# Reordering of the prologue streams on GpSimd, Scalar and Vector (context rounding, weight splitting, second layernorm's low part)

A Trainium2 kernel in raw Bass, reviewed for correctness before it was run.

## The reference

~~~python
import numpy as np
import jax
import jax.numpy as jnp
def _softmax(x, axis=-1):
    return jax.nn.softmax(x, axis=axis)
def _gelu(x):
    return jax.nn.gelu(x, approximate=True)
def _silu(x):
    return jax.nn.silu(x)
def _sigmoid(x):
    return jax.nn.sigmoid(x)
def _layernorm(x, axis=-1, eps=1e-05):
    m = jnp.mean(x, axis=axis, keepdims=True)
    v = jnp.var(x, axis=axis, keepdims=True)
    return (x - m) / jnp.sqrt(v + eps)
def _scatter_add(tgt, idx, src, axis=0):
    return tgt.at[idx].add(src)
def _segment_sum(src, seg, n):
    return jax.ops.segment_sum(src, seg, n)
kernel_name = 'mk_xattn_ffn_d1_seqx_r4_e16d03'
def setup_inputs(seed: int=0):
    np.random.seed(seed)
    _w = jnp.asarray
    def _rec_inputs():
        import jax
        import jax.numpy as jnp
        _rk = jax.random.key(seed)
        x = -7.109e-05 + 0.9999 * jax.random.normal(jax.random.fold_in(_rk, 1), (4, 512, 512), jnp.float32)
        _lenS = 512 - jax.random.randint(jax.random.fold_in(_rk, 7), (4,), 0, max(1, 512 // 4) + 1, jnp.int32)
        _lenS2 = 512 - jax.random.randint(jax.random.fold_in(_rk, 8), (4,), 0, max(1, 512 // 4) + 1, jnp.int32)
        _ctx_2048P = jax.random.normal(jax.random.fold_in(_rk, 11), (4, 16, 512), jnp.float32)
        _ctx_2048c = jax.random.dirichlet(jax.random.fold_in(_rk, 511), 0.3 * jnp.ones((16,), jnp.float32), (4, 512))
        _ctx_2048t = jnp.einsum('bsk,bkd->bsd', _ctx_2048c, _ctx_2048P)
        _ctx_2048t = _ctx_2048t * jax.lax.rsqrt(jnp.mean(jnp.square(_ctx_2048t)) + 1e-12) * 0.953939
        ctx_2048 = -3.05549e-07 + 0.0199987 * (_ctx_2048t + 0.3 * jax.random.normal(jax.random.fold_in(_rk, 611), (4, 512, 512), jnp.float32))
        return (x, ctx_2048)
    x, ctx_2048 = _rec_inputs()
    def _L0_xattn_setup():
        import jax, jax.numpy as jnp
        import numpy as np
        FP8_MAX = 448.0
        ACT_EPS = 0.0001
        W_EPS = 1e-06
        BLK = 128
        def quant_dequant_act_1x128(x):
            E, M, K = x.shape
            xb = x.reshape(E, M, K // BLK, BLK)
            amax = jnp.max(jnp.abs(xb), axis=-1, keepdims=True)
            safe = jnp.maximum(amax, ACT_EPS)
            q = (xb * (FP8_MAX / safe)).astype(jnp.float8_e4m3fn)
            return (q.astype(jnp.float32) * (safe / FP8_MAX)).reshape(E, M, K)
        def quant_dequant_weight_128x128(w):
            E, N, K = w.shape
            wb = w.reshape(E, N // BLK, BLK, K // BLK, BLK)
            amax = jnp.max(jnp.abs(wb), axis=(2, 4), keepdims=True)
            safe = jnp.maximum(amax, W_EPS)
            q = (wb * (FP8_MAX / safe)).astype(jnp.float8_e4m3fn)
            return (q.astype(jnp.float32) * (safe / FP8_MAX)).reshape(E, N, K)
        key = jax.random.key(seed)
        kx, kw = jax.random.split(key)
        E, M, K, N = (8, 1024, 512, 512)
        x = jax.random.normal(kx, (E, M, K), dtype=jnp.float32)
        weight = jax.random.normal(kw, (E, N, K), dtype=jnp.float32) * 0.02
        return {'x': x, 'weight': weight}
    _L0_xattn_all = _L0_xattn_setup()
    _L0_xattn_in = {k: v for k, v in _L0_xattn_all.items() if k in ()}
    del _L0_xattn_all
    def _L0_ffn_setup():
        import jax, jax.numpy as jnp
        import numpy as np
        H = 512
        I = 256
        K = 8
        E = 128
        TOPK = 4
        EPS = 1e-08
        key = jax.random.key(seed)
        ks = jax.random.split(key, 10)
        s = 0.02
        return {'x': jax.random.normal(ks[0], (4, 512, H), jnp.float32), 'w_router': jax.random.normal(ks[1], (H, E), jnp.float32) * s, 'w_gate': jax.random.normal(ks[2], (H, K * I), jnp.float32) * s, 'w_up': jax.random.normal(ks[3], (H, K * I), jnp.float32) * s, 'w_down': jax.random.normal(ks[4], (I, H), jnp.float32) * s, 'amplitudes': jax.random.normal(ks[5], (E, K, 2), jnp.float32) * 0.1, 'expert_scale': jnp.ones((E,), jnp.float32), 'shared_w_gate': jax.random.normal(ks[6], (H, 2 * I), jnp.float32) * s, 'shared_w_up': jax.random.normal(ks[7], (H, 2 * I), jnp.float32) * s, 'shared_w_down': jax.random.normal(ks[8], (2 * I, H), jnp.float32) * s}
    _L0_ffn_all = _L0_ffn_setup()
    _L0_ffn_in = {k: v for k, v in _L0_ffn_all.items() if k in ('w_router', 'w_gate', 'w_up', 'w_down', 'amplitudes', 'expert_scale', 'shared_w_gate', 'shared_w_up', 'shared_w_down')}
    del _L0_ffn_all
    return {'x': x, 'ctx_2048': ctx_2048, 'L0_ffn_w_router': _L0_ffn_in['w_router'], 'L0_ffn_w_gate': _L0_ffn_in['w_gate'], 'L0_ffn_w_up': _L0_ffn_in['w_up'], 'L0_ffn_w_down': _L0_ffn_in['w_down'], 'L0_ffn_amplitudes': _L0_ffn_in['amplitudes'], 'L0_ffn_expert_scale': _L0_ffn_in['expert_scale'], 'L0_ffn_shared_w_gate': _L0_ffn_in['shared_w_gate'], 'L0_ffn_shared_w_up': _L0_ffn_in['shared_w_up'], 'L0_ffn_shared_w_down': _L0_ffn_in['shared_w_down']}
def reference(x, ctx_2048, L0_ffn_w_router, L0_ffn_w_gate, L0_ffn_w_up, L0_ffn_w_down, L0_ffn_amplitudes, L0_ffn_expert_scale, L0_ffn_shared_w_gate, L0_ffn_shared_w_up, L0_ffn_shared_w_down):
    import jax
    import jax.numpy as jnp
    def _L0_xattn_ref(x, weight):
        import jax, jax.numpy as jnp
        import numpy as np
        FP8_MAX = 448.0
        ACT_EPS = 0.0001
        W_EPS = 1e-06
        BLK = 128
        def quant_dequant_act_1x128(x):
            E, M, K = x.shape
            xb = x.reshape(E, M, K // BLK, BLK)
            amax = jnp.max(jnp.abs(xb), axis=-1, keepdims=True)
            safe = jnp.maximum(amax, ACT_EPS)
            q = (xb * (FP8_MAX / safe)).astype(jnp.float8_e4m3fn)
            return (q.astype(jnp.float32) * (safe / FP8_MAX)).reshape(E, M, K)
        def quant_dequant_weight_128x128(w):
            E, N, K = w.shape
            wb = w.reshape(E, N // BLK, BLK, K // BLK, BLK)
            amax = jnp.max(jnp.abs(wb), axis=(2, 4), keepdims=True)
            safe = jnp.maximum(amax, W_EPS)
            q = (wb * (FP8_MAX / safe)).astype(jnp.float8_e4m3fn)
            return (q.astype(jnp.float32) * (safe / FP8_MAX)).reshape(E, N, K)
        xq = quant_dequant_act_1x128(x)
        wq = quant_dequant_weight_128x128(weight)
        return jnp.einsum('emk,enk->emn', xq, wq)
    def _L0_ffn_ref(x, w_router, w_gate, w_up, w_down, amplitudes, expert_scale, shared_w_gate, shared_w_up, shared_w_down):
        import jax, jax.numpy as jnp
        import numpy as np
        H = 512
        I = 256
        K = 8
        E = 128
        TOPK = 4
        EPS = 1e-08
        B, S, _ = x.shape
        T = B * S
        xt = x.reshape(T, H)
        probs = jax.nn.softmax(xt @ w_router, axis=-1)
        topk_p, topk_idx = jax.lax.top_k(probs, TOPK)
        topk_w = topk_p / (jnp.sum(topk_p, axis=-1, keepdims=True) + EPS)
        gate = (xt @ w_gate).reshape(T, K, I)
        up = (xt @ w_up).reshape(T, K, I)
        basis = jax.nn.silu(gate) * up
        p = amplitudes[..., 0] ** 2 + amplitudes[..., 1] ** 2
        mix = p / (jnp.sum(p, axis=-1, keepdims=True) + EPS)
        mix_sel = mix[topk_idx]
        mixed = jnp.einsum('tek,tki->tei', mix_sel, basis)
        down = jnp.einsum('tei,ih->teh', mixed, w_down)
        coeff = topk_w * expert_scale[topk_idx]
        out = jnp.einsum('teh,te->th', down, coeff)
        shared = jax.nn.silu(xt @ shared_w_gate) * (xt @ shared_w_up) @ shared_w_down
        out = out + shared
        return out.reshape(B, S, H)
    x = x + _L0_xattn_ref(_layernorm(x, axis=-1), ctx_2048)
    x = x + _L0_ffn_ref(_layernorm(x, axis=-1), L0_ffn_w_router, L0_ffn_w_gate, L0_ffn_w_up, L0_ffn_w_down, L0_ffn_amplitudes, L0_ffn_expert_scale, L0_ffn_shared_w_gate, L0_ffn_shared_w_up, L0_ffn_shared_w_down)
    return x
_drawn_inputs = setup_inputs
def setup_inputs(seed=0):
    import zlib
    import numpy as np
    out = dict(_drawn_inputs(seed))
    spreads = {'L0_ffn_expert_scale': (1.0, 0.6)}
    factors = {'L0_ffn_w_router': 8.0,
     'L0_ffn_w_gate': 4.639,
     'L0_ffn_w_up': 4.542,
     'L0_ffn_w_down': 4.53,
     'L0_ffn_amplitudes': 8.0,
     'L0_ffn_shared_w_gate': 2.759,
     'L0_ffn_shared_w_up': 2.702,
     'L0_ffn_shared_w_down': 2.705}
    for name, (base, spread) in spreads.items():
        noise = np.random.default_rng([zlib.crc32(name.encode()), seed]).standard_normal(out[name].shape)
        drawn = base * np.exp(spread * noise) if base else spread * noise
        out[name] = jnp.asarray(drawn.astype(out[name].dtype))
    for name, factor in factors.items():
        out[name] = (out[name] * factor).astype(out[name].dtype)
    return out
~~~

## The kernel before

This version passed the check below.

Parts that the change does not touch are left out, as marked.

~~~python
from contextlib import ExitStack
import concourse.bass as bass
from concourse import mybir
ALU = mybir.AluOpType
ACT = mybir.ActivationFunctionType
AX = mybir.AxisListType
F32 = mybir.dt.float32
F16 = mybir.dt.float16
BF16 = mybir.dt.bfloat16
U32 = mybir.dt.uint32
I32 = mybir.dt.int32
ABSMAX = bass.bass_isa.ReduceOp.absmax
P = 128
EXPONENT = 0x7F800000
FP8_MAX = 448.0
FP8_TINY = 2.0 ** -6
ROUND = 1.5 * 2.0 ** 20
ACT_EPS = 1e-4
W_EPS = 1e-6
LN_EPS = 1e-5
TOP_EPS = 1e-8
LN_GAIN = 2.0 ** 10
TO_2_14 = 2.0 ** -14
SMALLEST = 1e-30
# ... lines 25 to 39 left out
def build(nc, x, ctx, w_router, w_gate, w_up, w_down, amplitudes, expert_scale,
          s_gate, s_up, s_down, out):
    B, S, D = x.shape
    E = w_router.shape[1]
    I = w_down.shape[0]
    K = w_gate.shape[1] // I
    TOPK = 4
    KC = D // P
    NB = S // P
    TILES = B * NB
    CW = 512
    KPC = CW // I
    PAIRS = K // KPC
    IS = s_gate.shape[1]
    HW = I + IS
    HC = HW // P
    CHUNKS = 2 + 2 * (PAIRS + 1)
    DOWN = CHUNKS - 1
    GROUPS = [(0, 1)] + [(n, min(n + 2, CHUNKS)) for n in range(1, CHUNKS, 2)]
    assert IS == CW and D == CW and E == P and NB == 4
    STEPS = TILES // NB
    def slot_of(n):
        return {1: 0, 2: 1, 3: 2, 4: 3, 5: 4, 6: 0, 7: 1, 8: 2, 9: 4, 10: 0, DOWN: 3}[n]
    def slot_before(n):
        return max([m for m in range(1, n) if slot_of(m) == slot_of(n)], default=None)
# ... lines 65 to 69 left out
    with ExitStack() as stack:
        def sb(name, shape, dt=F32):
            return stack.enter_context(nc.sbuf_tensor(name, shape, dt))
        def sem(name):
            return stack.enter_context(nc.semaphore(name))
# ... lines 75 to 162 left out
        def bank(name):
            return stack.enter_context(nc.psum_tensor(name, [P, 512], F32))
# ... lines 165 to 199 left out
        CTX_STEPS, CTX_MASKS, CTX_ROUNDS = 4, 2, 2
        STAT_STEPS, RSTD_STEPS, XQ_STEPS, ATT_STEPS, LN_STEPS = 4, 2, 11, 16, 5
        TOP_STEPS, HID_STEPS, W_STEPS, MIX_STEPS, MIX_ACC = 12, 6, 4, 6, 8
# ... lines 203 to 219 left out
        def w_part(h, n):
            if n == 0:
                return wr[h][:].rearrange("p c w -> p (c w)")
            if n == DOWN:
                return wd[h][:].rearrange("p c w -> p (c w)")
            return wgu[h][:, n - 1].rearrange("p c w -> p (c w)")
        def w_staged(n):
            width = KC * E if n == 0 else HC * D if n == DOWN else KC * CW
            return y_out[:, 1, :] if n == 0 else stage[slot_of(n)][:, 0:width]
        def wait_scale(eng, n):
# ... lines 230 to 233 left out
        def wait_staged(eng, n):
            if n == 0:
                eng.wait_ge(router_in, 16)
            else:
                eng.wait_ge(stage_in[slot_of(n)], 16 * slot_uses(n) + (16 if n == DOWN else 0))
        block = stack.enter_context(nc.Block())
        @block.sync
        def _(sp):
# ... lines 242 to 245 left out
                             ).then_inc(ctx_loaded[k], 16)
            def load_x(t, j):
                if not isinstance(t, int) or t >= 2:
                    sp.wait_ge(att_step, ATT_STEPS * (t - 2) + NB)
                sp.dma_start(x_in[:, j % 2, :], x_t[bass.ds(t * P, P), :]).then_inc(x_loaded[j % 2], 16)
            def load_chunk(n):
                if n == 0:
                    sp.dma_start(y_out[:, 1, :].rearrange("p (c w) -> p c w", c=KC),
                                 w_router.rearrange("(c p) w -> p c w", p=P)).then_inc(router_in, 16)
                    return
                if slot_before(n):
                    wait_ready(sp, slot_before(n))
                elif slot_of(n) == 4:
                    sp.wait_ge(ctx_round, CTX_ROUNDS * NB)
                slot = stage[slot_of(n)]
                def put(dst0, src):
                    kc = src.shape[0] // P
                    w = src.shape[1]
                    sp.dma_start(slot[:, dst0:dst0 + kc * w].rearrange("p (c w) -> p c w", c=kc),
                                 src.rearrange("(c p) w -> p c w", p=P)).then_inc(stage_in[slot_of(n)], 16)
                if n == DOWN:
                    put(0, w_down)
                    put(I // P * D, s_down)
                else:
                    src = (s_gate, s_up) if n <= 2 else (w_gate, w_up)
                    col = 0 if n <= 2 else (n - 3) // 2 * CW
                    put(0, src[(n - 1) % 2][:, col:col + CW])
            def store(s, j):
                sp.wait_ge(down_read, s + 2)
                sp.dma_start(out_t[bass.ds(s * P, P), :], y_out[:, j % 2, :]).then_inc(stored[j % 2], 16)
            sp.sem_inc(stored[0], 16)
            sp.sem_inc(stored[1], 16)
            load_ctx(0, 0)
            load_x(0, 0)
            for j in range(1, NB):
                load_ctx(0, j)
            load_chunk(0)
            sp.dma_start(amp[:], amplitudes).then_inc(small_in, 16)
            sp.dma_start(escale[:], expert_scale.rearrange("(e o) -> e o", o=1)).then_inc(small_in, 16)
            load_chunk(1)
            load_chunk(2)
            load_x(1, 1)
            load_chunk(3)
            load_chunk(4)
            for n in (5, 6, 7, 8, DOWN, 9, 10):
                load_chunk(n)
                if n == 5:
                    load_x(2, 2)
            def step(b, j, ctxs, front, ahead):
                for k in ctxs:
                    load_ctx(b + 1, k)
                if ahead:
                    load_x(b * NB + (j + 2), j)
                store(b * NB + (j - 1), j - 1)
            wait_ready(sp, 9)
            by_round(sp, step)
            store(TILES - 1, TILES - 1)
            sp.wait_ge(stored[0], 16 * (TILES // 2) + 16)
            sp.wait_ge(stored[1], 16 * (TILES // 2) + 16)
        @block.gpsimd
        def _(pool):
            nc.gpsimd.memset(minus_half[:], -0.5).then_inc(made, 1)
            nc.gpsimd.iota(iota_i[:], [[1, P]], base=0, channel_multiplier=0).then_inc(made, 1)
            nc.gpsimd.memset(ident32[:], 0.0).then_inc(made, 1)
            pool.wait_ge(made, 3)
            nc.gpsimd.affine_select(out=ident32[:], in_=ident32[:], compare_op=ALU.not_equal, fill=1.0,
                                    base=0, pattern=[[-1, P]], channel_multiplier=1).then_inc(made, 1)
            def reduce_ctx(c, k):
                pool.wait_ge(ctx_maxed, c + 1)
                settle(pool, passed_pool)
                nc.gpsimd.partition_all_reduce(ctx_all[:, k], ctx_max[:, k], P, ABSMAX
                                               ).then_inc(ctx_reduced, 1)
            def scale_ctx(c, k):
                pool.wait_ge(ctx_step, CTX_STEPS * (c + 1))
                c4 = lambda a: a.rearrange("p (c n) -> p c n", c=KC)
                nc.gpsimd.tensor_tensor(c4(ctx_in[:, k]), c4(ctx_in[:, k]),
                                        ctx_mul[:, k].unsqueeze(2).to_broadcast([P, KC, P]), ALU.mult
                                        ).then_inc(ctx_scaled, 1)
            def round_ctx(c, k):
                ch = Chain(pool, ctx_round, CTX_ROUNDS, c)
                pool.wait_ge(ctx_mask, CTX_MASKS * (c + 1))
                ch.did(nc.gpsimd.tensor_tensor(ctx_in[:, k], ctx_in[:, k], ctx_m[:, k % 2], ALU.add))
                ch.sync()
                if not isinstance(c, int) or c >= 2:
                    pool.wait_ge(ctx_turned, c - 1)
                ch.did(nc.gpsimd.tensor_tensor(ctx_q[:, k % 2], ctx_in[:, k], ctx_m[:, k % 2], ALU.subtract))
                ch.end()
            def reduce_w(g):
                one = slice(*GROUPS[g])
                pool.wait_ge(w_summed, GROUPS[g][1])
                nc.gpsimd.partition_all_reduce(w_all[:, one], w_max[:, one], P, ABSMAX).then_inc(w_reduced, 1)
            def rstd_of(t):
                pool.wait_ge(stat_step, STAT_STEPS * (t + 1))
                nc.gpsimd.tensor_tensor(rstd[:], var[:], minus_half[:], ALU.pow).then_inc(rstd_done, 1)
            def rstd2_of(t):
                ch = Chain(pool, rstd2_done, RSTD_STEPS, t)
                pool.wait_ge(ln_step, LN_STEPS * t + 4)
                ch.did(nc.gpsimd.tensor_tensor(gain2[:], var2[:], minus_half[:], ALU.pow))
                ch.sync()
                ch.did(nc.gpsimd.tensor_tensor(shift2[:], neg_mean2[:], gain2[:], ALU.mult))
                ch.end()
            reduce_ctx(0, 0)
            rstd_of(0)
            reduce_ctx(1, 1)
            reduce_ctx(2, 2)
            round_ctx(0, 0)
            reduce_ctx(3, 3)
            reduce_w(0)
            round_ctx(1, 1)
            round_ctx(2, 2)
            reduce_w(1)
            round_ctx(3, 3)
            reduce_w(2)
            rstd2_of(0)
            rstd_of(1)
            reduce_w(3)
            rstd_of(2)
            reduce_w(4)
            rstd2_of(1)
            for g in range(5, len(GROUPS)):
                reduce_w(g)
            def step(b, j, ctxs, front, ahead):
                s = b * NB + j
                for k in ctxs:
                    reduce_ctx((b + 1) * NB + k, k)
                if ahead:
                    rstd_of(s + 2)
                if front:
                    rstd2_of(s + 1)
                for k in ctxs:
                    scale_ctx((b + 1) * NB + k, k)
                for k in ctxs:
                    round_ctx((b + 1) * NB + k, k)
            by_round(pool, step)
        @block.scalar
        def _(act):
            def sum_w(n):
                wait_staged(act, n)
                nc.scalar.activation(w_part(0, n).bitcast(BF16), w_staged(n), ACT.Abs,
                                     accum_out=w_max[:, n:n + 1]).then_inc(w_summed, 1)
            def scale_ctx(c, k):
                act.wait_ge(ctx_step, CTX_STEPS * (c + 1))
                for kc in range(KC):
                    part = ctx_in[:, k, kc * P:(kc + 1) * P]
                    ins = nc.scalar.activation(part, part, ACT.Copy, scale=ctx_mul[:, k, kc:kc + 1])
                ins.then_inc(ctx_scaled, 1)
            def split_w(n):
                wait_scale(act, n)
                dst = w_part(0, n)
                nc.scalar.activation(dst, w_staged(n), ACT.Copy, scale=w_scale[:, n:n + 1]
                                     ).then_inc(w_hi_done, 1)
            def keep_ctx(b, j):
                act.wait_ge(ctx_turned, b * NB + (j + 1))
                nc.scalar.copy(ctx_qT[:, b, :, j * P:(j + 1) * P] if isinstance(b, int) else
                               ctx_qT[:, bass.ds(b, 1), :, j * P:(j + 1) * P].rearrange("p o c n -> p (o c) n"),
                               turned[0].bitcast(BF16)[:, 0:KC * P].rearrange("p (c n) -> p c n", c=KC)
                               ).then_inc(ctx_kept, 1)
            def norm1(t, j):
                act.wait_ge(rstd_done, t + 1)
                wait_at(act, xq_step, XQ_STEPS * (t - 1) + 7 if not isinstance(t, int) or t else 0)
                nc.scalar.activation(y[:], x_in[:, j % 2, :], ACT.Identity, bias=neg_mean[:]).then_inc(y_done, 1)
                act.wait_ge(y_done, 2 * t + 1)
                nc.scalar.activation(y[:], y[:], ACT.Copy, scale=rstd[:]).then_inc(y_done, 1)
            def keep_x(t):
                act.wait_ge(x_turned, t + 1)
                wait_at(act, att_full, KC * t)
                nc.scalar.copy(x_qT[:].rearrange("p c n -> p (c n)"), turned[1].bitcast(BF16)[:, 0:KC * P]
                               ).then_inc(x_kept, 1)
            def norm2(t, j):
                act.wait_ge(rstd2_done, RSTD_STEPS * (t + 1))
                wait_at(act, ln_step, LN_STEPS * t)
                nc.scalar.activation(y2[:], x2[:, j % 2, :], ACT.Identity, bias=shift2[:], scale=gain2[:]
                                     ).then_inc(y2_done, 1)
                wait_at(act, z_turned, 2 * t)
                nc.scalar.activation(z[0][:], x2[:, j % 2, :], ACT.Identity, bias=shift2[:], scale=gain2[:]
                                     ).then_inc(z_hi_done, 1)
            def keep_z(t, j):
                for h in range(2):
                    act.wait_ge(z_turned, 2 * t + (h + 1))
                    nc.scalar.copy(zT[h][:, j % 2].rearrange("p c n -> p (c n)"), turned[h][:, 0:KC * P]
                                   ).then_inc(z_kept, 1)
            def exps(t):
                nc.scalar.preload_act_table(ACT.Exp)
                act.wait_ge(top_step, TOP_STEPS * t + 5)
                nc.scalar.activation(prob[:], logit[:], ACT.Exp, bias=neg_max[:], accum_out=prob_sum[:]
                                     ).then_inc(exp_done, 1)
                nc.scalar.preload_act_table(ACT.Silu)
            def keep_weight(t):
                act.wait_ge(weight_turned, t + 1)
                wait_at(act, coef_full, t)
                nc.scalar.copy(weightT[:], odd_ps[:, 0:P]).then_inc(weightT_kept, 1)
            def silus(t, j, p):
                k, par = use(t, p), parity(j, p)
                act.wait_ge(gate_full, k + 1)
                wait_at(act, pair_read, k)
                n = chunk(p)
                nc.scalar.activation(silu[:, par, :], gate_ps[par][:], ACT.Silu, scale=w_back[:, n:n + 1]
                                     ).then_inc(silu_done, 1)
            def h_hi(s, j):
                act.wait_ge(hid_step, HID_STEPS * s + 5)
                nc.scalar.activation(hs[0][:], hid[:, j % 2, :], ACT.Copy, scale=hid_scale[:]
                                     ).then_inc(h_hi_done, 1)
            def keep_h(s):
                for h in range(2):
                    act.wait_ge(h_turned, 2 * s + (h + 1))
                    nc.scalar.copy(hT[h][:].rearrange("p c n -> p (c n)"), turned[h][:, 0:HW]
                                   ).then_inc(h_kept, 1)
            norm1(0, 0)
            sum_w(0)
            scale_ctx(2, 2)
            sum_w(1)
            scale_ctx(3, 3)
            keep_ctx(0, 0)
            keep_ctx(0, 1)
            split_w(0)
            sum_w(2)
            keep_ctx(0, 2)
            keep_x(0)
            split_w(1)
            keep_ctx(0, 3)
            sum_w(3)
            split_w(2)
            sum_w(4)
            norm2(0, 0)
            norm1(1, 1)
            split_w(3)
            keep_z(0, 0)
            split_w(4)
            exps(0)
            sum_w(5)
            silus(0, 0, -1)
            sum_w(6)
            def step(b, j, ctxs, front, ahead):
                s, t = b * NB + j, b * NB + (j + 1)
                keep_weight(s)
                if front:
                    keep_x(t)
                    for k in turned_ctxs(b, j):
                        keep_ctx(b + 1, k)
                silus(s, j, 0)
                if ahead:
                    norm1(s + 2, j)
                silus(s, j, 1)
                if front:
                    norm2(t, j + 1)
                silus(s, j, 2)
                if front:
                    keep_z(t, j + 1)
                silus(s, j, 3)
                h_hi(s, j)
                if front:
                    silus(t, j + 1, -1)
                keep_h(s)
                if front:
                    exps(t)
            keep_weight(0)
            keep_x(1)
            split_w(5)
            sum_w(7)
            norm1(2, 0)
            split_w(6)
            sum_w(8)
            norm2(1, 1)
            silus(0, 0, 0)
            split_w(7)
            sum_w(9)
            split_w(8)
            sum_w(10)
            keep_z(1, 1)
            silus(0, 0, 1)
            split_w(9)
            sum_w(DOWN)
            split_w(10)
            silus(0, 0, 2)
            silus(0, 0, 3)
            split_w(DOWN)
            h_hi(0, 0)
            silus(1, 1, -1)
            keep_h(0)
            exps(1)
            by_round(act, step)
        @block.tensor
        def _(pe):
            HI_LO = ((0, 0), (0, 1), (1, 0))
            def turn_ctx(c, k):
                pe.wait_ge(ctx_round, CTX_ROUNDS * (c + 1))
                wait_at(pe, ctx_kept, c)
                ps = turned[0].bitcast(BF16)
                for kc in range(KC):
                    mm = nc.tensor.transpose(ps[:, kc * P:(kc + 1) * P], ctx_q[:, k % 2, kc * P:(kc + 1) * P], identb[:])
                mm.then_inc(ctx_turned, 1)
            def turn_x(t):
                pe.wait_ge(xq_step, XQ_STEPS * (t + 1))
                ps = turned[1].bitcast(BF16)
                for kc in range(KC):
                    mm = nc.tensor.transpose(ps[:, kc * P:(kc + 1) * P], x_q[:, kc * P:(kc + 1) * P], identb[:])
                mm.then_inc(x_turned, 1)
            def attend(t, b, kc):
                if kc == 0:
                    pe.wait_ge(x_kept, t + 1)
                    pe.wait_ge(ctx_kept, (b + 1) * NB)
                    wait_at(pe, down_read, t)
                elif kc == 1:
                    wait_at(pe, coef_done, t)
                else:
                    pe.wait_ge(att_step, ATT_STEPS * t + (kc - 1) * NB)
                ps = (even_ps, odd_ps)[kc % 2]
                rhs = (ctx_qT[:, b, kc, :] if isinstance(b, int) else
                       ctx_qT[:, bass.ds(b, 1), kc, :].rearrange("p o n -> p (o n)"))
                nc.tensor.matmul(ps[:], x_qT[:, kc, :], rhs, start=True, stop=True).then_inc(att_full, 1)
            def turn_z(t, *parts):
                for h in parts:
                    if h == 0:
                        pe.wait_ge(z_hi_done, t + 1)
                    else:
                        pe.wait_ge(ln_step, LN_STEPS * (t + 1))
                    for kc in range(KC):
                        mm = nc.tensor.transpose(turned[h][:, kc * P:(kc + 1) * P],
                                                 z[h][:, kc * P:(kc + 1) * P], ident16[:])
                    mm.then_inc(z_turned, 1)
            def route(t, j):
                pe.wait_ge(z_kept, 2 * (t + 1))
                if isinstance(t, int) and t == 0:
                    wait_ready(pe, 0)
                pe.wait_ge(att_step, ATT_STEPS * (t + 1))
                n = 0
                for kc in range(KC):
                    for a, w in HI_LO:
                        mm = nc.tensor.matmul(odd_ps[:, 0:E], zT[a][:, j % 2, kc, :], wr[w][:, kc, :],
                                              start=(n == 0), stop=(n == 3 * KC - 1))
                        n += 1
                mm.then_inc(logit_full, 1)
            def pair(t, j, p, between={}):
                k, par, n = use(t, p), parity(j, p), chunk(p)
                if 0 in between:
                    between[0]()
                wait_at(pe, pair_read, k)
                for i, (ps, full) in enumerate(((gate_ps[par], gate_full), (up_ps[par], up_full))):
                    if isinstance(t, int) and t == 0:
                        wait_ready(pe, n + i)
                    m = 0
                    for kc in range(KC):
                        if i + kc > 0 and KC * i + kc in between:
                            between[KC * i + kc]()
                        for a, w in HI_LO:
                            mm = nc.tensor.matmul(ps[:], zT[a][:, j % 2, kc, :], wgu[w][:, n - 1 + i, kc, :],
                                                  start=(m == 0), stop=(m == 3 * KC - 1))
                            m += 1
                    mm.then_inc(full, 1)
            def turn_h(s, h):
                if h == 0:
                    pe.wait_ge(h_hi_done, s + 1)
                else:
                    pe.wait_ge(hid_step, HID_STEPS * (s + 1))
                for hc in range(HC):
                    mm = nc.tensor.transpose(turned[h][:, hc * P:(hc + 1) * P],
                                             hs[h][:, hc * P:(hc + 1) * P], ident16[:])
                mm.then_inc(h_turned, 1)
            def turn_weight(t):
                pe.wait_ge(top_step, TOP_STEPS * (t + 1) - 2)
                nc.tensor.transpose(odd_ps[:, 0:P], weight[:], ident32[:]).then_inc(weight_turned, 1)
            def coefs(t):
                pe.wait_ge(weightT_kept, t + 1)
                if isinstance(t, int) and t == 0:
                    pe.wait_ge(mix_step, MIX_STEPS)
                nc.tensor.matmul(odd_ps[:, 0:K], weightT[:], mix[:], start=True, stop=True
                                 ).then_inc(coef_full, 1)
            def down(s):
                if isinstance(s, int) and s == 0:
                    wait_ready(pe, DOWN)
                n = 0
                for a, w in ((0, 0), (0, 1), (1, 0)):
                    if w == 0:
                        pe.wait_ge(h_kept, 2 * s + (a + 1))
                    for hc in range(HC):
                        mm = nc.tensor.matmul(even_ps[:], hT[a][:, hc, :], wd[w][:, hc, :],
                                              start=(n == 0), stop=(n == 3 * HC - 1))
                        n += 1
                mm.then_inc(down_full, 1)
            pe.wait_ge(consts, 3)
            for c in range(NB - 1):
                turn_ctx(c, c)
            turn_x(0)
            turn_ctx(NB - 1, NB - 1)
            for kc in range(KC):
                attend(0, 0, kc)
# ... lines 632 to 660 left out
        def _(dve):
# ... lines 662 to 752 left out
            def stats2(t, j):
# ... lines 754 to 762 left out
                return ch
            def z_lo(ch, t):
                dve.wait_ge(y2_done, t + 1)
                dve.wait_ge(z_hi_done, t + 1)
# ... lines 767 to 815 left out
                    dve.wait_ge(pair_read, k + 2)
                    nc.vector.tensor_reduce(shared_top[:, 0:1], hid[:, j % 2, I:HW], AX.X, ALU.max,
                                            apply_absolute_value=True).then_inc(shared_max, 1)
                    return
                dve.wait_ge(pair_read, k + 2)
                dve.wait_ge(coef_done, t + 1)
                mixed = hid[:, j % 2, 0:I]
                for i in range(KPC):
                    kk = p * KPC + i
                    part = basis[:, i * I:(i + 1) * I]
                    if kk == 0:
                        ins = nc.vector.tensor_scalar(mixed, part, coef[:, 0:1], None, ALU.mult)
                    else:
                        dve.wait_ge(mix_acc, MIX_ACC * t + kk)
                        ins = nc.vector.scalar_tensor_tensor(mixed, part, coef[:, kk:kk + 1], mixed,
                                                             ALU.mult, ALU.add)
                    ins.then_inc(mix_acc, 1)
            def scale_h(s, j):
                ch = Chain(dve, hid_step, HID_STEPS, s)
                dve.wait_ge(mix_acc, MIX_ACC * (s + 1))
                dve.wait_ge(shared_max, s + 1)
                ch.did(nc.vector.tensor_scalar(hid_max[:, 0:1], shared_top[:], SMALLEST, None, ALU.max))
                ch.did(nc.vector.tensor_reduce(hid_max[:, 1:2], hid[:, j % 2, 0:I], AX.X, ALU.max,
                                               apply_absolute_value=True))
                ch.sync()
                ch.did(nc.vector.tensor_scalar(hid_tmp[:], hid_max[:, 1:2], hid_max[:, 0:1], TO_2_14,
                                               ALU.max, ALU.mult))
                ch.sync()
                ch.did(nc.vector.tensor_scalar(hid_unscale[:].bitcast(U32), hid_tmp[:].bitcast(U32),
                                               EXPONENT, None, ALU.bitwise_and))
                ch.sync()
                ch.did(nc.vector.reciprocal(hid_scale[:], hid_unscale[:]))
                return ch
            def split_h(ch, s, j):
                dve.wait_ge(h_hi_done, s + 1)
                ch.sync()
                ch.did(nc.vector.scalar_tensor_tensor(hs[1][:], hid[:, j % 2, :], hid_scale[:], hs[0][:],
                                                      ALU.mult, ALU.subtract))
                ch.end()
            def finish(s, j):
                nc.vector.tensor_tensor(out_scale[:], hid_unscale[:], w_unscale[:, DOWN:DOWN + 1], ALU.mult
                                        ).then_inc(out_scaled, 1)
                dve.wait_ge(down_full, s + 1)
                dve.wait_ge(out_scaled, s + 1)
                dve.wait_ge(stored[j % 2], (s - j % 2) * 8 + 16)
                nc.vector.scalar_tensor_tensor(y_out[:, j % 2, :], even_ps[:], out_scale[:], x2[:, j % 2, :],
                                               ALU.mult, ALU.add).then_inc(down_read, 1)
            def scale_w(g):
                ch = Chain(dve, w_step, W_STEPS, g)
                one = slice(*GROUPS[g])
                dve.wait_ge(w_reduced, g + 1)
                ch.did(nc.vector.tensor_scalar(w_tmp[:, one], w_all[:, one], SMALLEST, TO_2_14,
                                               ALU.max, ALU.mult))
                ch.sync()
                ch.did(nc.vector.tensor_scalar(w_unscale[:, one].bitcast(U32), w_tmp[:, one].bitcast(U32),
                                               EXPONENT, None, ALU.bitwise_and))
                ch.sync()
                ch.did(nc.vector.reciprocal(w_scale[:, one], w_unscale[:, one]))
                ch.did(nc.vector.tensor_scalar(w_back[:, one], w_unscale[:, one], 1.0 / LN_GAIN, None, ALU.mult))
                ch.end()
            def lo_w(n):
                dve.wait_ge(w_hi_done, n + 1)
                wait_scale(dve, n)
                nc.vector.scalar_tensor_tensor(w_part(1, n), w_staged(n), w_scale[:, n:n + 1], w_part(0, n),
                                               ALU.mult, ALU.subtract).then_inc(w_ready, 1)
            def mixes():
                ch = Chain(dve, mix_step, MIX_STEPS, 0)
                dve.wait_ge(small_in, 32)
                ch.did(nc.vector.tensor_tensor(amp_sq[:], amp[:], amp[:], ALU.mult))
                ch.sync()
                ch.did(nc.vector.tensor_tensor(power[:], amp_sq[:, :, 0], amp_sq[:, :, 1], ALU.add))
                ch.sync()
                ch.did(nc.vector.tensor_reduce(power_sum[:, 0:1], power[:], AX.X, ALU.add))
                ch.sync()
                ch.did(nc.vector.tensor_scalar(power_sum[:, 0:1], power_sum[:, 0:1], TOP_EPS, None, ALU.add))
                ch.sync()
                ch.did(nc.vector.reciprocal(power_sum[:, 1:2], power_sum[:, 0:1]))
                ch.sync()
                ch.did(nc.vector.tensor_scalar(mix[:], power[:], power_sum[:, 1:2], escale[:],
                                               ALU.mult, ALU.mult))
                ch.end()
            dve.wait_ge(made, 4)
            nc.vector.tensor_copy(identb[:], ident32[:]).then_inc(consts, 1)
            nc.vector.tensor_copy(ident16[:], ident32[:]).then_inc(consts, 1)
            nc.vector.tensor_copy(iota[:], iota_i[:]).then_inc(consts, 1)
            max_ctx(0, 0)
            stats(0, 0)
            max_ctx(0, 1)
            max_ctx(0, 2)
            scales_ctx(0, 0)
            scale_ctx(0, 0)
            mask_ctx(0, 0)
            max_ctx(0, 3)
            scales_ctx(0, 1)
            scale_ctx(1, 1)
            scales_ctx(0, 2)
            mask_ctx(0, 1)
            mask_ctx(0, 2)
            scales_ctx(0, 3)
            scale_w(0)
            quantise_x(0, 0)
            scale_w(1)
            mask_ctx(0, 3)
            mixes()
            lo_w(0)
            lo_w(1)
            attention(0, 0)
            ln = stats2(0, 0)
            stats(1, 1)
            scale_w(2)
            lo_w(2)
            z_lo(ln, 0)
            quantise_x(1, 0)
            top_chain = largest(0)
            lo_w(3)
            pick(top_chain, 0)
            combine(0, 0, -1)
            scale_w(3)
            def step(b, j, ctxs, front, ahead):
                s, t = b * NB + j, b * NB + (j + 1)
                bu = b + 1 if j + 2 >= NB else b
                for k in ctxs:
                    max_ctx(b + 1, k)
                if ahead:
                    stats(s + 2, j)
                coefficients(s)
                for k in ctxs:
                    scales_ctx(b + 1, k)
                if front:
                    attention(t, j + 1)
                combine(s, j, 0)
                if front:
                    ln = stats2(t, j + 1)
                combine(s, j, 1)
                if front:
                    z_lo(ln, t)
                for k in ctxs[:1]:
                    mask_ctx(b + 1, k)
                if ahead:
                    quantise_x(s + 2, bu)
                combine(s, j, 2)
                combine(s, j, 3)
                hid_chain = scale_h(s, j)
                if front:
                    top_chain = largest(t)
                split_h(hid_chain, s, j)
                for k in ctxs[1:]:
                    mask_ctx(b + 1, k)
                if front:
                    pick(top_chain, t)
                if front:
                    combine(t, j + 1, -1)
                finish(s, j)
            stats(2, 0)
            coefficients(0)
            lo_w(4)
            lo_w(5)
            attention(1, 1)
            ln = stats2(1, 1)
            scale_w(4)
            lo_w(6)
            z_lo(ln, 1)
            combine(0, 0, 0)
            lo_w(7)
            quantise_x(2, 0)
            scale_w(5)
            lo_w(8)
            combine(0, 0, 1)
            lo_w(9)
            scale_w(6)
            lo_w(10)
            combine(0, 0, 2)
            combine(0, 0, 3)
            hid_chain = scale_h(0, 0)
            top_chain = largest(1)
            split_h(hid_chain, 0, 0)
            lo_w(DOWN)
            pick(top_chain, 1)
            combine(1, 1, -1)
            finish(0, 0)
            by_round(dve, step)
_INS = ["x", "ctx_2048", "L0_ffn_w_router", "L0_ffn_w_gate", "L0_ffn_w_up", "L0_ffn_w_down",
        "L0_ffn_amplitudes", "L0_ffn_expert_scale", "L0_ffn_shared_w_gate", "L0_ffn_shared_w_up",
        "L0_ffn_shared_w_down"]
def kernel(**inputs):
    import numpy as _np
    import concourse.bacc as _bacc
    from concourse import mybir as _mybir
    from concourse.bass_utils import run_bass_kernel_spmd as _run
    nc = _bacc.Bacc("TRN2", target_bir_lowering=False, num_devices=1)
    arrays, args = {}, []
    for name in _INS:
        a = _np.ascontiguousarray(inputs[name])
        arrays[f"in_{name}"] = a
        args.append(nc.dram_tensor(f"in_{name}", a.shape, _mybir.dt.from_np(a.dtype), kind="ExternalInput").ap())
    x = inputs["x"]
    args.append(nc.dram_tensor("out_0", x.shape, _mybir.dt.float32, kind="ExternalOutput").ap())
    build(nc, *args)
    r = _run(nc, [arrays], core_ids=[0])
    return r.results[0]["out_0"]
~~~

## The change

The change reorders work in the unrolled prologue so that critical results come out sooner. GpSimd finishes rounding the fourth context tile before it reduces the next weight group, so the first attention can start earlier. Vector makes the low half of the normalised tile before a weight remainder. Scalar and Vector move the down-projection weight's split and remainder ahead of the last pair's silu and combine. The arithmetic, buffers and semaphore targets stay the same.

~~~diff
--- before.py
+++ after.py
@@ -352,10 +352,10 @@
             reduce_ctx(3, 3)
             reduce_w(0)
             round_ctx(1, 1)
             round_ctx(2, 2)
+            round_ctx(3, 3)
             reduce_w(1)
-            round_ctx(3, 3)
             reduce_w(2)
             rstd2_of(0)
             rstd_of(1)
             reduce_w(3)
@@ -516,10 +516,10 @@
             split_w(9)
             sum_w(DOWN)
             split_w(10)
             silus(0, 0, 2)
+            split_w(DOWN)
             silus(0, 0, 3)
-            split_w(DOWN)
             h_hi(0, 0)
             silus(1, 1, -1)
             keep_h(0)
             exps(1)
@@ -922,10 +922,10 @@
             attention(0, 0)
             ln = stats2(0, 0)
             stats(1, 1)
             scale_w(2)
+            z_lo(ln, 0)
             lo_w(2)
-            z_lo(ln, 0)
             quantise_x(1, 0)
             top_chain = largest(0)
             lo_w(3)
             pick(top_chain, 0)
@@ -984,13 +984,13 @@
             lo_w(9)
             scale_w(6)
             lo_w(10)
             combine(0, 0, 2)
+            lo_w(DOWN)
             combine(0, 0, 3)
             hid_chain = scale_h(0, 0)
             top_chain = largest(1)
             split_h(hid_chain, 0, 0)
-            lo_w(DOWN)
             pick(top_chain, 1)
             combine(1, 1, -1)
             finish(0, 0)
             by_round(dve, step)
~~~

## The check

The check is the build for the chip, then a run in the instruction-level simulator with its race detector on. The run must end, and the outputs must be finite and agree with the reference within bounds. The ways it can end:

A. it passes
B. a data race: two accesses to the same memory (SBUF, PSUM or DRAM) that nothing orders, a PSUM bank conflict among them
C. a semaphore race: a wait that different increments can meet, or an increment or clear that is not ordered with a wait and can change what the wait sees
D. deadlock or hang: instructions wait on each other for ever, whether the build finds the cycle, the simulator stops, or the run times out
E. NaN or inf turns up in an output or on the way
F. wrong values: finite, but they differ from the reference by more than the check allows
G. a read of memory that was never written or still holds another tile's data, or an access out of bounds
H. the build refuses the kernel: no space, an operand or instruction that the hardware rules do not allow, or a check of the builder such as low-precision accumulation
I. the chip stops the program with an error

## The review, before the run

The kernel is raw Bass with hand-written semaphores, and each engine's stream blocks in order at every `wait_ge`. Moving a call therefore moves its waits, and each move has to be checked against the order of the other engines.

**GpSimd: `round_ctx(3, 3)` now before `reduce_w(1)`. This place deserves the least trust.**
- `round_ctx(3, 3)` executes `pool.wait_ge(ctx_mask, CTX_MASKS * (c + 1))`, which is 2 * 4 = 8.
- The masks come from `mask_ctx` on Vector. Its body is not shown, but the wait implies two increments per tile, and no shown GpSimd, Scalar or SP code raises `ctx_mask`. The value 8 needs `mask_ctx(0, 3)`.
- Vector's order is unchanged here: `mask_ctx(0, 1)`, `mask_ctx(0, 2)`, `scales_ctx(0, 3)`, `scale_w(0)`, `quantise_x(0, 0)`, `scale_w(1)`, `mask_ctx(0, 3)`.
- `scale_w(1)` starts with `dve.wait_ge(w_reduced, g + 1)`, a wait for 2.
- `w_reduced` is raised once per `reduce_w`. `reduce_w(0)` brings it to 1, and only `reduce_w(1)` brings it to 2.
- `reduce_w(1)` now stands behind `round_ctx(3, 3)` on GpSimd.

This closes a cycle. GpSimd holds at `ctx_mask` = 6, waiting for 8. Vector holds at `w_reduced` = 1, waiting for 2. Each one's next increment lies behind its own wait. Before the change, `reduce_w(1)` needed only `w_summed` >= 3 (`GROUPS[1]` is (1, 3)), so Vector passed `scale_w(1)` and then made the mask.

The other engines cannot break the cycle:
- Scalar reaches `sum_w(2)`, so `w_summed` gets to 3, but that wait is never reached on GpSimd. Scalar then stops in `split_w(1)`, whose scale comes from `scale_w(1)`.
- TensorE finishes `turn_ctx(2, 2)` and `turn_x(0)`, then stops in `turn_ctx(3, 3)` at `ctx_round` >= 8 with 6 present.
- SP stops at chunk 5 (slot 4), on `sp.wait_ge(ctx_round, CTX_ROUNDS * NB)`, again 8.

**The other wait in `round_ctx(3, 3)`.** `ctx_turned` >= 2 is met by `turn_ctx(1, 1)`, so reuse of `ctx_q[:, 1]` is ordered.

**Vector: `z_lo(ln, 0)` before `lo_w(2)`.** It waits for `y2_done` and `z_hi_done` of tile 0, from `norm2(0, 0)`. That needs `rstd2_of(0)`, `split_w(2)` and `sum_w(4)`, and none of these needs `lo_w(2)`. Chunk 7, the next user of slot 1, is loaded later. This move is safe alone.

**Scalar: `split_w(DOWN)` before `silus(0, 0, 3)`.** It needs the scale from `scale_w(6)`, which Vector issues before `lo_w(10)` and `combine(0, 0, 2)`. `sum_w(DOWN)` already precedes it on Scalar. `combine(0, 0, 3)` is not needed, so this adds no cycle.

**Vector: `lo_w(DOWN)` before `combine(0, 0, 3)`.** It waits on `w_hi_done` >= 12 from the moved split, which needs only work before `silus(0, 0, 3)`. The order of `lo_w` calls is still 10, then `DOWN`, so `w_ready` counts keep their meaning. The moves on the two engines match.

**Buffers, PSUM, shapes and numerics.** No operand, bank, dtype or increment changes. TensorE's stream is untouched. The waits that guard reuse of `ctx_q`, `turned`, stage slots and `wd` travel with their calls. No new race or unwritten read is visible before the stall, and the program stalls long before any output is stored.

Chances: A 2%, B 1%, C 1%, D 95%, E 0%, F 0%, G 0%, H 1%, I 0%.

Forecast: D.

## The result

The version deadlocked.

~~~text
DeadlockException: Deadlock detected!
simulate(): machine quiescent with 19 timeline(s) still parked — deadlock:
  core 0 I-1157: parked on SemWait { wait: SyncWait { sync_type: semaphore, id: 130, ant_name: Some("ctx_round"), wait_mode: sem_ge_imm, wait_value: Some(8), wait_reg: None }, receive_overhead_ns: 12 }
  core 0 I-297: parked on SemWait { wait: SyncWait { sync_type: semaphore, id: 129, ant_name: Some("ctx_mask"), wait_mode: sem_ge_imm, wait_value: Some(8), wait_reg: None }, receive_overhead_ns: 35 }
  core 0 I-299: parked on DeviceAcquire { device: Engine { engine: Pool, component: WAIT_STAGE }, role: OTHER, parts: DeviceParts { mask: 65535, mode: 0 } }
  core 0 I-3129: parked on SemWait { wait: SyncWait { sync_type: semaphore, id: 119, ant_name: Some("w_reduced"), wait_mode: sem_ge_imm, wait_value: Some(2), wait_reg: None }, receive_overhead_ns: 7 }
  core 0 I-3131: parked on DeviceAcquire { device: Engine { engine: DVE, component: WAIT_STAGE }, role: OTHER, parts: DeviceParts { mask: 65535, mode: 0 } }
  core 0 I-3133: parked on DeviceAcquire { device: Engine { engine: DVE, component: WAIT_STAGE }, role: OTHER, parts: DeviceParts { mask: 65535, mode: 0 } }
  core 0 I-3134: parked on DeviceAcquire { device: Engine { engine: DVE, component: WAIT_STAGE }, role: OTHER, parts: DeviceParts { mask: 65535, mode: 0 } }
  core 0 I-3136: parked on DeviceAcquire { device: Engine { engine: DVE, component: WAIT_STAGE }, role: OTHER, parts: DeviceParts { mask: 65535, mode: 0 } }
  core 0 I-533: parked on SemWait { wait: SyncWait { sync_type: semaphore, id: 120, ant_name: Some("w_step"), wait_mode: sem_ge_imm, wait_value: Some(8), wait_reg: None }, receive_overhead_ns: 8 }
  core 0 I-535: parked on DeviceAcquire { device: Engine { engine: Activation, component: WAIT_STAGE }, role: OTHER, parts: DeviceParts { mask: 65535, mode: 0 } }
  core 0 I-537: parked on DeviceAcquire { device: Engine { engine: Activation, component: WAIT_STAGE }, role: OTHER, parts: DeviceParts { mask: 65535, mode: 0 } }
  core 0 I-539: parked on DeviceAcquire { device: Engine { engine: Activation, component: WAIT_STAGE }, role: OTHER, parts: DeviceParts { mask: 65535, mode: 0 } }
  core 0 I-541: parked on DeviceAcquire { device: Engine { engine: Activation, component: WAIT_STAGE }, role: OTHER, parts: DeviceParts { mask: 65535, mode: 0 } }
  core 0 I-543: parked on DeviceAcquire { device: Engine { engine: Activation, component: WAIT_STAGE }, role: OTHER, parts: DeviceParts { mask: 65535, mode: 0 } }
[cut]
~~~

## The repair

A later version passed the same check. Against the failing version:

~~~diff
--- before.py
+++ after.py
@@ -347,20 +347,20 @@
             reduce_ctx(0, 0)
             rstd_of(0)
             reduce_ctx(1, 1)
             reduce_ctx(2, 2)
             round_ctx(0, 0)
             reduce_ctx(3, 3)
             reduce_w(0)
             round_ctx(1, 1)
             round_ctx(2, 2)
+            reduce_w(1)
             round_ctx(3, 3)
-            reduce_w(1)
             reduce_w(2)
             rstd2_of(0)
             rstd_of(1)
             reduce_w(3)
             rstd_of(2)
             reduce_w(4)
             rstd2_of(1)
             for g in range(5, len(GROUPS)):
                 reduce_w(g)
~~~

## Why

**The lines at fault.** On GpSimd the change put `round_ctx(3, 3)` in front of `reduce_w(1)`. The Vector stream was not changed at this spot. It still runs `scale_w(0)`, `quantise_x(0, 0)`, `scale_w(1)`, `mask_ctx(0, 3)`. The two orders contradict each other.

**Code order on each engine.**
- GpSimd: `reduce_w(0)`, `round_ctx(1, 1)`, `round_ctx(2, 2)`, `round_ctx(3, 3)`, then `reduce_w(1)`. The wait is in `round_ctx(3, 3)`: `pool.wait_ge(ctx_mask, CTX_MASKS * (c + 1))`, which is 2 * 4 = 8. The increment GpSimd owes, `.then_inc(w_reduced, 1)` in `reduce_w(1)`, comes after that wait.
- Vector: `scale_w(1)`, then `mask_ctx(0, 3)`. The wait is in `scale_w(1)`: `dve.wait_ge(w_reduced, g + 1)`, which is 2. The masks of context tile 3 come after that wait.

GpSimd therefore waits for Vector's `mask_ctx(0, 3)`. Vector, stopped in front of it, waits for GpSimd's `reduce_w(1)`. `w_reduced` stands at 1, from `reduce_w(0)`. `ctx_mask` should stand at 6, from three masked tiles. The body of `mask_ctx` is left out, and the message prints wanted values, not reached ones, so the 6 is inferred from `CTX_MASKS`.

**The message.**
- I-297 is parked on `ctx_mask` at 8, and I-299 behind it on the Pool engine's wait stage.
- I-3129 is parked on `w_reduced` at 2, with four more printed entries on the DVE wait stage.
- These two are the cycle; the other printed waits follow from it.
- I-533, on `w_step` at 8, fits `split_w(1)` on Scalar, because `scale_w(0)` and `scale_w(1)` together make `W_STEPS` * 2 = 8. The body of `wait_scale` is left out.
- I-1157, on `ctx_round` at 8, is either `turn_ctx(3, 3)` on TensorE or the slot 4 load of chunk 5 on SP. Both wait for 8, and the printed part does not say which it is.

**Why the earlier version ran.** There `reduce_w(1)` stood before `round_ctx(3, 3)`. It needed only `w_summed` at 3, which Scalar reaches with `sum_w(2)`. Nothing on the way to `sum_w(2)` needs the fourth rounded tile: `keep_ctx(0, 1)` needs `ctx_turned` at 2, and `split_w(0)` needs the scale from `scale_w(0)`. Vector then passed `scale_w(1)` and made the mask.

**The repair.** It is one swap. `reduce_w(1)` goes back in front of `round_ctx(3, 3)`, so GpSimd issues the call that brings `w_reduced` to 2 before it waits for the masks of context tile 3. No wait is loosened or removed, so the cycle is cured rather than hidden.

The other three hunks stay as they were in the failing version: `z_lo(ln, 0)` before `lo_w(2)`, `split_w(DOWN)` before `silus(0, 0, 3)`, and `lo_w(DOWN)` before `combine(0, 0, 3)`. The repaired version passes with them in place, so they do not cause a stall by themselves, and the cycle above uses none of them.

**What is not settled.** Another way to break the cycle would be to keep the new GpSimd order and move `mask_ctx(0, 3)` in front of `scale_w(1)` on Vector. That is not run, and the left-out body of `mask_ctx` may hold further waits.

## On a chip

A chip should hang as well: the two waits come from the kernel's own semaphores and each stands in front of the increment the other needs, which the code shows. The Trainium skill's page "Debugging Trainium Hangs" lists an unsatisfiable set of semaphore waits as a cause of kernel hangs, and the run would end in an execution timeout; no chip run is shown.

## The review in hindsight

The review was right in both letter and cause. The deciding step was to take the moved call's wait, turn it into the number 8, and look for its producer in the Vector stream, which is unchanged at this spot: "The value 8 needs `mask_ctx(0, 3)`." It then saw that `scale_w(1)` stands in front of that producer and waits for the `reduce_w(1)` that had just been moved back.

It also foresaw the stops that follow. The tool prints waits on `ctx_mask` at 8, `w_reduced` at 2 and `ctx_round` at 8, all named in the review. The wait on `w_step` at 8 agrees with its "Scalar then stops in `split_w(1)`". Its clearing of the other three moves is borne out by the repaired version, which keeps them and passes.

The value `ctx_mask` = 6 rested on a body that is left out. The review said so when it derived the wait.

## What to carry to other kernels

When a call moves within one engine's in-order stream, list the waits it now puts in front of the calls it overtook, and the increments those calls owe to other engines. For each such wait, find the producer in the other engine's stream and read what that engine must pass first; if it needs an increment that now stands behind that same wait, and nothing else raises that semaphore far enough, the two engines stop for good. Check each move of a reordering change on its own and then together with the others: here three of the four were harmless, and putting one pair of calls back was enough.
